# A change to a kernel

A Trainium2 kernel in raw Bass. Each change is traced through the code before it is run; then its result is given, and at the end why.

## The inputs

From the reference program:

~~~python
kernel_name = 'mk_recurrent_d1_jaxref_r4_9cc255'
~~~

The reference program's inputs, by name, type and shape:

~~~text
L0_attn_u: float32 [8, 1024, 256]
L0_attn_D: float32 [256]
L0_attn_Lambda_re: float32 [64]
L0_attn_Lambda_im: float32 [64]
L0_attn_log_dt: float32 [256]
L0_attn_W_re: float32 [256, 64]
L0_attn_W_im: float32 [256, 64]
L0_ffn_w_gate: float32 [704, 256]
L0_ffn_w_up: float32 [704, 256]
L0_ffn_w_down: float32 [256, 704]
~~~

## The kernel

This version passes the check below. Parts that the changes do not touch are left out, as marked.

~~~python
from contextlib import ExitStack
import numpy as np
import concourse.bass as bass
from concourse import mybir
F32 = mybir.dt.float32
F16 = mybir.dt.float16
BF16 = mybir.dt.bfloat16
U32 = mybir.dt.uint32
ALU = mybir.AluOpType
ACT = mybir.ActivationFunctionType
AX_X = mybir.AxisListType.X
AX_XY = mybir.AxisListType.XY
RMAX = bass.bass_isa.ReduceOp.max
P = 128
SEQS, LSEQ, H = 8, 1024, 256
NT = SEQS * LSEQ // P
NP = NT // 2
BPS = LSEQ // P
TAPS = 128
NS = 64
I = 704
BLK = 16
NB = I // BLK
XB = H // BLK
KT = H // P
NC = 2 * (NB + XB)
RT = (I + P - 1) // P
NC11 = 2 * I // P
JO, JI = 8, 2
C4 = 4
NQ = H // C4
G8 = 8
EPS = 1e-5
TINY = 1e-12
SHRINK = 1.0 + 2.0 ** -22
XS = 2.0 ** 11
CS = 2.0 ** 8
MAGIC = 1.5 * 2.0 ** 23
SQ = 0.15625 * 2.0 ** 22
C0 = 1.375 * 2.0 ** 22
EXPONENT = 0x7F800000
class Steps:
    def __init__(self, eng, sem):
        self.eng, self.sem, self.n = eng, sem, 0
    def mark(self, ins):
        ins.then_inc(self.sem, 1)
        self.n = self.n + 1
        return ins
    def settle(self, upto=None):
        self.eng.wait_ge(self.sem, self.n if upto is None else upto)
def after(eng, sem, value):
    if not isinstance(value, int) or value > 0:
        eng.wait_ge(sem, value)
def build(nc, u, u_rev, D, Lre, Lim, logdt, Wre, Wim, wg, wu, wd, out):
    kpad = nc.dram_tensor("kpad", (H, 2, 3 * P), F16)
# ... lines 56 to 58 left out
    with ExitStack() as ctx:
        ctx.enter_context(nc.allow_non_contiguous_dma(reason="a small load of D"))
        def sb(name, shape, dt):
            return ctx.enter_context(nc.sbuf_tensor(name, shape, dt))
        def sem(name):
            return ctx.enter_context(nc.semaphore(name))
        xh = sb("xh", [P, NQ, 2, NT, C4], F16)
        gbuf = sb("gbuf", [P, NT, H], F32)
# ... lines 67 to 72 left out
        con = sb("con", [P, 8], F32)
# ... lines 74 to 76 left out
        def carve(words):
            used[0] += words
            assert used[0] <= 14336
            return work[:, used[0] - words:used[0]]
# ... lines 81 to 85 left out
        LATE = used[0]
# ... lines 87 to 94 left out
        by_blk = [v.rearrange("p (c k) -> p c k", k=BLK) for v in vb]
        d_bf, r_f16 = (rbuf.bitcast(dt).rearrange("p (c k) -> p c k", k=BLK) for dt in (BF16, F16))
        su = [0]
        def small(words):
            su[0] += words
            assert su[0] <= 864
            return sm[:, su[0] - words:su[0]]
        HB, XH = slice(0, 2 * NB), slice(2 * NB, NC)
        bm, s_, rs, fl = (small(NC) for _ in range(4))
        shi = small(NC).bitcast(BF16).rearrange("p (c i) -> p c i", i=JI)
        slo = small(NC).bitcast(F16).rearrange("p (c i) -> p c i", i=JI)
        mt, p2, ti = small(2), small(2), small(2)
        gsc = [small(2) for _ in range(2)]
        rs_c, nm_c = small(NT), small(NT)
        fin = [carved.rearrange("p (t h) -> p t h", t=4) for carved in (xT_words, xhl_words)]
        ps = ctx.enter_context(nc.psum_tensor("ps", [P, 4096], F32))
        p_gu = ps[:, 0:2 * I]
        p_hT = ps[:, 1536:1536 + I].bitcast(F16).rearrange("p (c t) -> p c t", c=NC11)
        p_hT2 = ps[:, 0:I].bitcast(F16).rearrange("p (c t) -> p c t", c=NC11)
        p_dn2 = ps[:, 3072:3072 + H]
        p_dn = ps[:, 2560:3072].rearrange("p (t h) -> p t h", t=2)
        p_cv = ps[:, 3072:3584].rearrange("p (c t) -> p c t", c=G8)
        p_xT = ps[:, 3584:4096].bitcast(F16).rearrange("p (t c k) -> p t c k", t=2, c=4)
        yv = xh[:, :, :, :, :].rearrange("p q a t c -> p (q a t c)").bitcast(F32).rearrange(
            "p (q t c) -> p q t c", q=NQ, t=NT)
        def by_four(tiles):
            return tiles.rearrange("p t (q c) -> p t q c", c=C4)
        def x_part(part, g):
            return xh[:, :, part, bass.ds(g * 4, 4), :].rearrange("p q t c -> p t q c")
        s_small = sem("s_small")
# ... lines 125 to 129 left out
        dve_n = sem("dve_n")
# ... lines 131 to 172 left out
        nm_ok = sem("nm_ok")
        fl_ok = sem("fl_ok")
        ln_ok = sem("ln_ok")
        a_xs = sem("a_xs")
        a_hi = sem("a_hi")
        a_lv = sem("a_lv")
        x_in = [sem(f"x_in{i}") for i in range(2)]
        x_n = sem("x_n")
        x_r = sem("x_r")
        x_hl = sem("x_hl")
        x_tp = sem("x_tp")
        x_tc = sem("x_tc")
        t_in = [sem(f"t_in{i}") for i in range(2)]
        cv_h = sem("cv_h")
        cv_e = sem("cv_e")
        gu_p = sem("gu_p")
        sg_a = sem("sg_a")
        h_v = sem("h_v")
        v_v = sem("v_v")
        sq_a = sem("sq_a")
        p2_v = sem("p2_v")
        gs_a = sem("gs_a")
        s_v = sem("s_v")
        sh_a = sem("sh_a")
        hl_v = sem("hl_v")
        hT_p = sem("hT_p")
        hT_a = sem("hT_a")
        dn_p = sem("dn_p")
        g_a = sem("g_a")
        f_in = [sem(f"f_in{i}") for i in range(2)]
        f_p = sem("f_p")
# ... lines 204 to 206 left out
        RW = RT * H
        WW = 2 * RW + 2 * I
        scr, late = [0], [LATE - 1024]
        def scratch(words):
            scr[0] += words
            assert scr[0] <= LATE - 1024
            return work[:, scr[0] - words:scr[0]]
        def lasting(words):
            late[0] += words
            assert late[0] <= LATE
            return work[:, late[0] - words:late[0]]
# ... lines 218 to 237 left out
        mxi, mxo, mp2, minv = (lasting(4) for _ in range(4))
# ... lines 239 to 250 left out
        W_MATS = ((0, nbk), (nbk, 2 * nbk), (2 * nbk, WW // BLK))
        W_COLS = (slice(0, RW), slice(RW, 2 * RW), slice(2 * RW, WW))
# ... lines 253 to 259 left out
        def by_block(words, b0, b1):
            sc = wrs[:, b0:b1].rearrange("p (b k) -> p b k", k=1).to_broadcast([P, b1 - b0, BLK])
            return words.rearrange("p (b k) -> p b k", k=BLK), sc
        def part_of(cols, out, part, width, scale):
            q = r_f16[:, cols, :].rearrange("p (t b) k -> p t (b k)", b=width // BLK)
            o = out[:, :, part * width:(part + 1) * width]
            sc = scale[:, cols, :].rearrange("p c (o i) -> p c o i", o=1)
            return q, o, sc.to_broadcast([P, cols.stop - cols.start, JO, JI])
        def columns(x, ch):
            return slice(0 if ch else 2 * NB, NC if x else 2 * NB)
        def pieces(x, ch):
            c = columns(x, ch)
            if not ch:
                return [c]
            middle = NC // 2 if x else NB
            return [slice(0, middle), slice(middle, c.stop)]
        def pieces_before(it):
            return 2 * it + 1 if not isinstance(it, int) or it > 0 else it + 2
        C_GATE, C_FLOOR, C_DOWN, C_CONV, C_ROUND = range(5)
# ... lines 279 to 288 left out
        NF = NT // 4
        S_CONV, S_OUT = NP // 4, NP // 4 * 3
        PEEL = 4
        FIRST = (NP - 2 - S_OUT) * 2 + 2
        @block.sync
        def _(sp):
            def load_x(p, par):
                after(sp, x_r, p - 1)
                sp.dma_start(xin[1 - par], u_t[:, bass.ds(p * 2, 2), :]).then_inc(x_in[par], 16)
# ... lines 298 to 324 left out
            def store_filter():
                sp.wait_ge(k_split, 2)
                for part, src in enumerate((kh, kl)):
                    for a in range(8):
                        sp.dma_start(
                            bass.AP(kpad, part * 3 * P + P - 1 + 16 * a, [[16 * 6 * P, 16], [6 * P, 16], [1, 16]]),
                            src[16 * a:16 * a + 16, :].rearrange("p (g b) -> p g b", b=16)).then_inc(k_dram, 16)
            def load_t(n, par):
                after(sp, cv_h, n - 1)
                sp.dma_start(tpl[par], bass.AP(kpad, n * (4 * 6 * P), [[1, P], [3 * P, 8], [1, 2 * P]])
                             ).then_inc(t_in[par], 16)
            def final_in(n, par):
                sp.dma_start(fin[par], u_t[:, bass.ds(n * 4, 4), :]).then_inc(f_in[par], 16)
            def final_out(n, par):
                sp.wait_ge(f_m[par], n // 2 * 16 + 16)
                sp.dma_start(out_t[:, 4 * n:4 * n + 4, :], gbuf[:, 4 * n:4 * n + 4, :]).then_inc(f_out, 16)
# ... lines 341 to 363 left out
            for it in range(S_OUT, NP - 1):
# ... lines 365 to 367 left out
                if it == NP - 2:
                    sp.wait_ge(x_tp, NP)
                    final_in(FIRST + 1, 1)
                    sp.wait_ge(gu_p, NT)
                    final_in(FIRST, 0)
                for par in range(2):
                    final_out(n + par, par)
            for n, (par, t0, t1) in enumerate(((0, 0, 4), (1, 0, 3), (1, 3, 4))):
                sp.wait_ge(f_l, n + 1)
                tile = 4 * (FIRST + par)
                sp.dma_start(out_t[:, tile + t0:tile + t1, :], fin[par][:, t0:t1, :]).then_inc(f_out, 16)
            sp.wait_ge(f_out, 16 * (FIRST + 3))
        @block.gpsimd
        def _(pool):
            own = Steps(pool, pool_n)
            nc.gpsimd.memset(dk, 0.0).then_inc(s_const, 1)
            for t in (id16[:], id32):
                own.mark(nc.gpsimd.memset(t, 0.0))
                own.settle()
                own.mark(nc.gpsimd.affine_select(out=t, in_=t, compare_op=ALU.not_equal, fill=1.0, base=0,
                                                 pattern=[[-1, P]], channel_multiplier=1))
            own.mark(nc.gpsimd.memset(flip, 0.0))
            own.settle()
            own.mark(nc.gpsimd.affine_select(out=flip, in_=flip, compare_op=ALU.not_equal, fill=1.0, base=1 - P,
                                             pattern=[[1, P]], channel_multiplier=1))
            nc.gpsimd.memset(zero, 0.0).then_inc(k_zero, 1)
            pool.wait_ge(k_zero, 1)
            def final(n, par):
                pool.wait_ge(g_a, n * 4 + 4)
                pool.wait_ge(cv_e, H // G8)
                gc = by_four(gbuf[:, 4 * n:4 * n + 4, :])
                yc = yv[:, :, 4 * n:4 * n + 4, :].rearrange("p q t c -> p t q c")
                nc.gpsimd.tensor_tensor(gc, gc, yc, ALU.mult).then_inc(f_p, 1)
                pool.wait_ge(f_p, n + 1)
                after(pool, f_m[par], n // 2 * 16)
                nc.gpsimd.dma_start(gbuf[:, 4 * n:4 * n + 4, :], u_t[:, 4 * n:4 * n + 4, :], accum_op=ALU.add
                                    ).then_inc(f_m[par], 16)
            pool.wait_ge(w_blk, 1)
            for words, b0, b1 in ((w_gu, 0, 2 * nbk), (w_dn, 2 * nbk, WW // BLK)):
                q, sc = by_block(words, b0, b1)
                nc.gpsimd.tensor_tensor(q, q, sc, ALU.mult).then_inc(w_v, 1)
            pool.wait_ge(w_max, 1)
            nc.gpsimd.partition_all_reduce(mxo[:, 0:3], mxi[:, 0:3], P, RMAX).then_inc(w_all, 1)
            pool.wait_ge(k_wt, 1)
            pool.wait_ge(k_sin, 4)
            for m in range(2):
                rows = uu[:, 16 + 8 * m:24 + 8 * m, :]
                own.mark(nc.gpsimd.tensor_tensor(rows, rows, wt[:, m, :].rearrange("p (o h) -> p o h", o=1)
                                                 .to_broadcast([P, 8, H]), ALU.mult))
            own.settle()
            nc.gpsimd.tensor_tensor(uu[:, 16:24, :], uu[:, 16:24, :], uu[:, 24:32, :], ALU.add).then_inc(k_aw, 1)
            for n, cols in enumerate((slice(0, RW), slice(2 * RW, WW))):
                pool.wait_ge(w_e, n + 1)
                own.mark(nc.gpsimd.tensor_tensor(wraw[:, cols], we[n], wraw[:, cols], ALU.subtract))
                own.settle()
                nc.gpsimd.tensor_tensor(wraw[:, cols], we[n], wraw[:, cols], ALU.subtract).then_inc(w_rp, 1)
            pool.wait_ge(k_af, 1)
            nc.gpsimd.memset(sd_lo[:, :, I:RT * P], 0.0).then_inc(w_pad, 1)
            pool.wait_ge(w_sc, 1)
            pool.wait_ge(w_rp, 2)
            q, sc = by_block(w_dn, 2 * nbk, WW // BLK)
            nc.gpsimd.tensor_tensor(q, q, sc, ALU.mult).then_inc(w_d, 1)
            pool.wait_ge(k_max, 1)
            nc.gpsimd.partition_all_reduce(mxo[:, 3:4], mxi[:, 3:4], P, RMAX).then_inc(k_all, 1)
            for n in range(FIRST):
                final(n, n % 2)
        @block.scalar
        def _(act):
            def a_scale(g):
                for t in range(4):
                    tile = gbuf[:, bass.ds(g * 4 + t, 1), :].rearrange("p o h -> p (o h)")
                    ins = nc.scalar.activation(tile, tile, ACT.Identity, scale=rs_c[:, bass.ds(g * 4 + t, 1)],
                                               bias=nm_c[:, bass.ds(g * 4 + t, 1)])
                ins.then_inc(a_xs, 1)
            def a_high(g, count):
                act.wait_ge(a_xs, count)
                act.wait_ge(k_max, 1)
                nc.scalar.activation(x_part(0, g), by_four(gbuf[:, bass.ds(g * 4, 4), :]), ACT.Copy).then_inc(a_hi, 1)
            def x_norm(p, par):
                act.wait_ge(x_in[par], (p - par) * 8 + 16)
                for t in range(2):
                    tile = xin[1 - par][:, t, :]
                    ins = nc.scalar.activation(tile, tile, ACT.Identity, scale=rstd[:, bass.ds(p * 2 + t, 1)],
                                               bias=nmr[:, bass.ds(p * 2 + t, 1)])
                ins.then_inc(x_n, 1)
            def x_copy(p, par):
                act.wait_ge(x_tp, p + 1)
                after(act, gu_p, p * 2 - 2)
                nc.scalar.copy(xT[par], p_xT).then_inc(x_tc, 1)
            def h_copy(n, par, src=p_hT):
                act.wait_ge(hT_p, n + 1)
                after(act, dn_p, n - 1)
                nc.scalar.copy(hT[par], src).then_inc(hT_a, 1)
            def silu_gate(m):
                act.wait_ge(gu_p, m + 1)
                after(act, h_v, m)
                nc.scalar.activation(sg, p_gu[:, 0:I], ACT.Silu, scale=con[:, C_GATE:C_GATE + 1]).then_inc(sg_a, 1)
            def silu_out(n, t, par, src=None):
                act.wait_ge(dn_p, n + 1)
                nc.scalar.activation(gbuf[:, bass.ds(n, 1), :].rearrange("p o h -> p (o h)"),
                                     p_dn[:, t, :] if src is None else src, ACT.Silu,
                                     scale=gsc[par][:, t:t + 1]).then_inc(g_a, 1)
            def square(it, pp, x, ch):
                after(act, hl_v, it - 1)
                after(act, x_hl, it * 2 + 4 if x else 2 * NP)
                for n, c in enumerate(pieces(x, ch)):
                    act.wait_ge(v_v, pieces_before(it) + (n + 1))
                    nc.scalar.activation(d_bf[:, c], by_blk[pp][:, c], ACT.Square,
                                         scale=float(SQ ** 0.5)).then_inc(sq_a, 1)
            def down_scale(p, par):
                act.wait_ge(p2_v, p + 1)
                after(act, g_a, p * 2 - 2)
                nc.scalar.activation(gsc[par], p2, ACT.Copy, scale=con[:, C_DOWN:C_DOWN + 1]).then_inc(gs_a, 1)
            def scale_hi(it, x, ch):
                cols = columns(x, ch)
                act.wait_ge(s_v, it + 3)
                after(act, x_hl, it * 2 + 4 if x else 2 * NP)
                after(act, hl_v, it - 1)
                s2 = s_[:, cols].rearrange("p (c i) -> p c i", i=1).to_broadcast([P, cols.stop - cols.start, JI])
                nc.scalar.activation(shi[:, cols, :], s2, ACT.Copy, scale=XS).then_inc(sh_a, 1)
            def y_copy(c8):
                act.wait_ge(cv_h, c8 * 2 + 2)
                nc.scalar.activation(yv[:, bass.ds(c8 * 2, 2), :, :],
                                     p_cv.rearrange("p (a c) t -> p a t c", a=2), ACT.Copy,
                                     scale=con[:, C_CONV:C_CONV + 1]).then_inc(cv_e, 1)
            def step(it, par, x, xt, xn, gu, ch, td, a2=False, cv=False):
                if td:
                    h_copy(it * 2 - 4, 0)
                if a2:
                    a_scale(it * 2)
                if gu:
                    silu_gate(it * 2)
                square(it, 1 - par, x, ch)
                if ch:
                    down_scale(it - 1, 1 - par)
                if gu:
                    scale_hi(it, x, ch)
                if td:
                    if a2:
                        act.wait_ge(a_lv, it * 2 - 2)
                    silu_out(it * 2 - 4, 0, par)
                if cv:
                    y_copy(it * 2 - 2 * S_CONV)
                if td:
                    h_copy(it * 2 - 3, 1)
                if a2:
                    a_high(it * 2, it + (NT // 8 + 1))
                    a_high(it * 2 + 1, it + (NT // 8 + 1))
                if gu:
                    silu_gate(it * 2 + 1)
                if xt:
                    x_copy(it + 1, 1 - par)
                if xn:
                    x_norm(it + 3, 1 - par)
                if td:
                    silu_out(it * 2 - 3, 1, par)
                if cv:
                    y_copy(it * 2 - 2 * S_CONV + 1)
            act.wait_ge(s_small, 16 * 5)
            nc.scalar.activation(dt, dt, ACT.Exp).then_inc(k_exp, 1)
            nc.scalar.activation(lre, lre, ACT.Exp).then_inc(k_exp, 1)
            act.wait_ge(k_log, 1)
            for r in range(8):
                ins = nc.scalar.activation(uu[:, 24 + r, :], ang, ACT.Identity, scale=float(16 * r), bias=phi[:, 2:3])
            ins.then_inc(k_row4, 1)
            for i in range(4):
                act.wait_ge(*((k_row, i + 1) if i < 3 else (k_row4, 1)))
                nc.scalar.activation(kk[:, 8 * i:8 * i + 8, :], uu[:, 8 * i:8 * i + 8, :], ACT.Identity,
                                     bias=phi[:, 3:4]).then_inc(k_turn, 1)
# ... lines 537 to 541 left out
            for r, m in rows:
                nc.scalar.activation(kk[:, r, :], lgm, ACT.Exp, scale=float(m)).then_inc(k_sin, 1)
            act.wait_ge(w_v, 2)
            for d, cols in zip(w_d16, W_COLS):
                nc.scalar.activation(d, wraw[:, cols], ACT.Square, scale=float(SQ ** 0.5)).then_inc(w_sq, 1)
            act.wait_ge(w_sq, 3)
            for n, d in enumerate((w_d16[0], w_d16[2])):
# ... lines 549 to 565 left out
            def weights_out(n0, n1):
                for n in range(n0, n1, 2):
                    act.wait_ge(w_tr, n + 1)
                    src, dst = w_out[n]
                    nc.scalar.copy(dst, src).then_inc(w_ca, 1)
# ... lines 571 to 603 left out
        def _(dve):
            own = Steps(dve, dve_n)
            V = nc.vector
            def a_low(g):
                dve.wait_ge(a_hi, g + 1)
                V.tensor_tensor(x_part(1, g), by_four(gbuf[:, bass.ds(g * 4, 4), :]), x_part(0, g), ALU.subtract
                                ).then_inc(a_lv, 1)
            def scales(it, pp, x, ch):
                cols = columns(x, ch)
                if x:
                    dve.wait_ge(x_n, it + 3)
                if ch:
                    dve.wait_ge(h_v, it * 2)
                own.mark(V.tensor_reduce(bm[:, cols], by_blk[pp][:, cols], AX_X, ALU.max,
                                         apply_absolute_value=True))
                after(dve, sh_a, it)
                own.settle()
                own.mark(V.scalar_tensor_tensor(rs[:, cols], bm[:, cols], SHRINK / 6.0, fl[:, cols], ALU.mult, ALU.max))
                rs_done = own.n
                ins = V.scalar_tensor_tensor(s_[:, cols], bm[:, cols], 1.0 / 6.0, fl[:, cols], ALU.mult, ALU.max)
                own.mark(ins) if ch else ins.then_inc(s_v, 1)
                own.settle(rs_done)
                own.mark(V.reciprocal(rs[:, cols], rs[:, cols]))
            def inverse(pp, x, ch):
                own.settle()
                for c in pieces(x, ch):
                    v = by_blk[pp][:, c]
                    sc = rs[:, c].rearrange("p (c k) -> p c k", k=1).to_broadcast([P, c.stop - c.start, BLK])
                    V.tensor_tensor(v, v, sc, ALU.mult).then_inc(v_v, 1)
            def h_largest(it):
                own.settle()
                after(dve, gs_a, it - 1)
                own.mark(V.tensor_reduce(mt, s_[:, HB].rearrange("p (t b) -> p t b", t=2), AX_X, ALU.max))
                own.settle()
                V.tensor_scalar(p2.bitcast(U32), mt.bitcast(U32), EXPONENT, None, ALU.bitwise_and).then_inc(p2_v, 1)
            def h_normalise(it):
                dve.wait_ge(p2_v, it)
                own.mark(V.reciprocal(ti, p2))
                own.settle()
                sh = s_[:, HB].rearrange("p (t b) -> p t b", t=2)
                return V.tensor_tensor(sh, sh, ti.rearrange("p (t o) -> p t o", o=1).to_broadcast([P, 2, NB]), ALU.mult)
            def twice(cols):
                return s_[:, cols].rearrange("p (c i) -> p c i", i=1).to_broadcast([P, cols.stop - cols.start, JI])
            def scale_hi(cols):
                own.settle()
                own.mark(V.tensor_scalar(shi[:, cols, :], twice(cols), XS, None, ALU.mult))
                own.settle()
            def scale_lo(cols):
                own.mark(V.scalar_tensor_tensor(slo[:, cols, :], twice(cols), XS, shi[:, cols, :], ALU.mult, ALU.subtract))
            def round_a(it, pp, n, c):
                dve.wait_ge(sq_a, pieces_before(it) + (n + 1))
                v = by_blk[pp][:, c]
                own.mark(V.scalar_tensor_tensor(v, d_bf[:, c], C0, v, ALU.add, ALU.subtract))
            def round_b(pp, c, seen):
                own.settle(seen)
                return V.scalar_tensor_tensor(r_f16[:, c], d_bf[:, c], C0, by_blk[pp][:, c], ALU.add, ALU.subtract)
            def x_parts(p, par):
                dve.wait_ge(x_r, p + 1)
                after(dve, x_tp, p - 1)
                for part, scale in enumerate((shi, slo)):
                    q, o, sc = part_of(XH, xhl[par], part, H, scale)
                    V.tensor_tensor(o, q, sc, ALU.mult).then_inc(x_hl, 1)
            def x_first(p):
                scales(p - 2, 1 - p, True, False)
                inverse(1 - p, True, False)
            def x_second(p):
                dve.wait_ge(s_v, p + 1)
                scale_hi(XH)
                scale_lo(XH)
                round_a(p - 2, 1 - p, 0, XH)
                round_b(1 - p, XH, own.n).then_inc(x_r, 1)
                own.settle()
            def h_mult(m, t, par):
                dve.wait_ge(sg_a, m + 1)
                V.tensor_tensor(vb[par][:, I * t:I * t + I], sg, p_gu[:, I:2 * I], ALU.mult).then_inc(h_v, 1)
            def h_parts(p, par, only=(0, 1)):
                own.settle()
                after(dve, hT_p, p * 2 - 2)
                t0, t1 = only[0], only[-1] + 1
                for part, scale in enumerate((shi, slo)):
                    q, o, sc = part_of(slice(NB * t0, NB * t1), hilo[par][:, t0:t1], part, I, scale)
                    ins = V.tensor_tensor(o, q, sc, ALU.mult)
                    own.mark(ins) if part == 0 else ins.then_inc(hl_v, 1)
            own.mark(V.memset(fl[:, XH], TINY))
            own.mark(V.memset(fl[:, HB], 0.0))
# ... lines 689 to 727 left out
            def statistics(i):
                dve.wait_ge(s_xa[i], 16)
                for t in range(NT // 4 * i, NT // 4 * (i + 1)):
                    own.mark(V.bn_stats(stt[:, t * 6:t * 6 + 6], gbuf[:, t, :]))
# ... lines 732 to 742 left out
            own.settle()
            V.tensor_tensor(va, va, rq, ALU.add).then_inc(v_ok, 1)
            def powers(cols):
                own.mark(V.tensor_scalar(mxo[:, cols], mxo[:, cols], 1e-30, None, ALU.max))
                own.settle()
                own.mark(V.tensor_scalar(mp2[:, cols].bitcast(U32), mxo[:, cols].bitcast(U32), EXPONENT, None,
                                         ALU.bitwise_and))
                own.settle()
                own.mark(V.reciprocal(minv[:, cols], mp2[:, cols]))
            dve.wait_ge(w_all, 1)
            dve.wait_ge(w_max, 1)
            powers(slice(0, 3))
            own.mark(V.tensor_scalar(con[:, C_GATE:C_GATE + 1], mp2[:, 0:1], XS ** -2, None, ALU.mult))
            own.settle()
            own.mark(V.tensor_scalar(con[:, C_FLOOR:C_FLOOR + 1], minv[:, 1:2], TINY * XS ** 2, None, ALU.mult))
            own.mark(V.tensor_scalar(con[:, C_DOWN:C_DOWN + 1], mp2[:, 1:2], mp2[:, 2:3], XS ** -4, ALU.mult, ALU.mult))
            dve.wait_ge(w_v, 2)
            for m, (a, b) in enumerate(W_MATS):
                ins = V.tensor_scalar(wrs[:, a:b], wbm[:, a:b], minv[:, m:m + 1], XS, ALU.mult, ALU.mult)
                own.mark(ins) if m < 2 else ins.then_inc(w_sc, 1)
            dve.wait_ge(q_ok, 1)
            own.mark(V.reciprocal(rq, sq0))
# ... lines 765 to 776 left out
            dve.wait_ge(rn_ok, 1)
            V.tensor_scalar(nm_c, rn_r[:, NT:2 * NT], CS, None, ALU.mult).then_inc(nm_ok, 1)
            dve.wait_ge(fl_ok, 1)
            own.mark(V.tensor_copy(rstd[:], ps[:, 0:NT]))
            V.tensor_copy(nmr[:], ps[:, NT:2 * NT]).then_inc(ln_ok, 1)
            dve.wait_ge(k_aw, 1)
            a1 = uu[:, 16:24, :]
# ... lines 784 to 810 left out
            for m, (lo, src, hi) in enumerate(((gu_lo[0], wraw[:, W_COLS[0]], gu_hi[0]),
                                               (gu_lo[1], wraw[:, W_COLS[1]], gu_hi[1]),
                                               (dn_lo, dn_src, dn_hi[0]))):
                dve.wait_ge(w_h, m + 1)
                V.tensor_tensor(lo, src, hi, ALU.subtract).then_inc(w_lo, 1)
                if m == 0:
                    x_first(1)
            def weights_out(n0, n1):
                for n in range(n0, n1, 2):
                    dve.wait_ge(w_tr, n + 1)
                    src, dst = w_out[n]
                    V.tensor_copy(dst, src).then_inc(w_cp, 1)
            weights_out(0, 8)
            x_second(1)
# ... lines 825 to 828 left out
            def split_filter():
                dve.wait_ge(k_all, 1)
                powers(slice(3, 4))
                own.settle()
                V.tensor_scalar(con[:, C_CONV:C_CONV + 1], mp2[:, 3:4], 1.0 / (XS * CS), None, ALU.mult).then_inc(con_ok, 1)
                own.mark(V.tensor_scalar(kt, kt, minv[:, 3:4], XS, ALU.mult, ALU.mult))
                own.settle()
                V.tensor_copy(kh, kt).then_inc(k_split, 1)
                dve.wait_ge(k_split, 1)
                V.tensor_tensor(kl, kt, kh, ALU.subtract).then_inc(k_split, 1)
            def step(it, par, x, gu, ch, a2=False):
                pp = 1 - par
                cols, parted = columns(x, ch), pieces(x, ch)
                scales(it, pp, x, ch)
                inverse(pp, x, ch)
                if ch:
                    h_largest(it)
                if gu:
                    h_mult(it * 2, 0, par)
                if ch:
                    h_normalise(it).then_inc(s_v, 1)
                for n, c in enumerate(parted):
                    round_a(it, pp, n, c)
                dve.wait_ge(s_v, it + 3)
                dve.wait_ge(sh_a, it + 1)
                scale_lo(cols)
                last = round_b(pp, cols, own.n - 1)
                if x:
                    last.then_inc(x_r, 1)
                else:
                    own.mark(last)
                if ch:
                    if x:
                        dve.wait_ge(x_r, it + 3)
                    h_parts(it - 1, pp)
                if x:
                    own.settle()
                    x_parts(it + 2, par)
                if a2:
                    a_low(it * 2)
                    a_low(it * 2 + 1)
                if gu:
                    h_mult(it * 2 + 1, 1, par)
            own.mark(V.tensor_scalar(fl[:, HB], fl[:, HB], con[:, C_FLOOR:C_FLOOR + 1], None, ALU.add))
            own.settle()
            dve.wait_ge(k_free, 4)
# ... lines 875 to 879 left out
            own.settle()
            V.tensor_reduce(mxi[:, 3:4], kt, AX_X, ALU.max, apply_absolute_value=True).then_inc(k_max, 1)
            for it in range(PEEL):
                start = own.n
# ... lines 884 to 887 left out
            def loop(s0, s1, a2):
                start = own.n
                with dve.Fori(0, (s1 - s0) // 2) as q:
                    for par in range(2):
                        own.n = q * (2 * per_step) + (start + par * per_step)
                        step(q * 2 + (s0 + par), par, True, True, True, a2)
                own.n = start + per_step * (s1 - s0)
# ... lines 895 to 919 left out
        def _(pe):
            T = nc.tensor
# ... lines 922 to 932 left out
            for g in range(16):
                last = T.matmul(ps[:, 256 * g:256 * g + 256],
                                amat[:, :, g], fmat[:, :, g], start=True, stop=True)
                if g % 4 == 3:
                    last.then_inc(k_mm, 1)
            pe.wait_ge(k_free, 4)
            for n in range(8):
                mat, part, k = n // 4, n // 2 % 2, n % 2
                pe.wait_ge((w_h, w_lo)[part], mat + 1)
                src = (st_hi, st_lo)[part].rearrange("p (m t k c) -> p m t k c", m=2, t=RT, k=KT)
                dst = ps[:, 512 * n:512 * n + I // 2].bitcast(F16)
                for t in range(RT):
                    w = min(P, I - t * P)
                    last = T.transpose(dst[:, t * P:t * P + w], src[0:w, mat, t, k, :], id16[0:w, 0:w])
                last.then_inc(w_tr, 1)
            pe.wait_ge(w_pad, 1)
            for n in range(5):
                sem_out, count = (w_ca, n // 2 + 1) if n % 2 else (w_cp, n // 2 + 1)
                pe.wait_ge(sem_out, count)
                pe.wait_ge(*((w_h, 4) if n < 3 else (w_lo, 3)))
                src, c0, chunks = (sd_hi, 4 * n, NC11) if n < 3 else (sd_lo, 4 * (n - 3), RT)
                dst = ps[:, 512 * n:512 * n + 512].bitcast(F16).rearrange("p (c h) -> p c h", h=H)
                for c in range(c0, min(c0 + 4, chunks)):
                    for t in range(2):
                        last = T.transpose(dst[:, c - c0, t * P:t * P + P], src[:, t, c * P:c * P + P], id16[:])
                last.then_inc(w_tr, 1)
            pe.wait_ge(w_cp, 7)
            pe.wait_ge(w_ca, 6)
            def x_transpose(p, par):
                pe.wait_ge(x_hl, p * 2 + 2)
                after(pe, x_tc, p)
                for t in range(2):
                    for c in range(4):
                        last = T.transpose(p_xT[:, t, c, :], xhl[par][:, t, c * P:c * P + P], id16[:])
                last.then_inc(x_tp, 1)
            def gate_up(m, t, par, first):
                if first is not None:
                    pe.wait_ge(x_tc, first)
                after(pe, h_v, m)
                spans = [(0, 512), (512, 1024), (1024, 2 * I)]
                todo = [(0, 0), (0, 1), (1, 0), (1, 1), (2, 0), (3, 0)]
                for n, (c, part) in enumerate(todo):
                    for a, b in spans:
                        last = T.matmul(p_gu[:, a:b], xT[par][:, t, c, :], wgu[:, part, c % 2, a:b],
                                        start=(n == 0), stop=(n == len(todo) - 1))
                last.then_inc(gu_p, 1)
            def h_transpose(n, t, par, dst=p_hT):
                after(pe, hT_a, n if dst is p_hT else n - 1)
                for c in range(NC11):
                    last = T.transpose(dst[:, c, :], hilo[par][:, t, c * P:c * P + P], id16[:])
                last.then_inc(hT_p, 1)
            def down(n, t, dst=None):
                dst = p_dn[:, t, :] if dst is None else dst
                pe.wait_ge(hT_a, n + 1)
                if dst is not p_dn2:
                    after(pe, g_a, n - 1)
                for c in range(NC11):
                    T.matmul(dst, hT[t][:, c, :], wdh[:, c, :], start=(c == 0), stop=False)
                for c in range(RT):
                    last = T.matmul(dst, hT[t][:, c, :], wdl[:, c, :], start=False, stop=(c == RT - 1))
                last.then_inc(dn_p, 1)
            def conv(c8, half):
                pe.wait_ge(t_in[half], c8 * 16 + 16)
                if half == 0:
                    after(pe, cv_e, c8)
                for c in range(4):
                    col = xh[:, bass.ds(c8 * 2 + half, 1), :, :, c].rearrange("p q a t -> p (q a) t")
                    dst = p_cv[:, 4 * half + c, :]
                    dst1 = dst.rearrange("p (s b) -> p s b", b=BPS)[:, :, 1:BPS]
                    for n, (tp, xp) in enumerate(((0, 0), (0, 1), (1, 0))):
                        T.matmul(dst, tpl[half][:, 2 * c + tp, 0:P], col[:, xp, :],
                                 start=(n == 0), stop=False)
                    for n, (tp, xp) in enumerate(((0, 0), (0, 1), (1, 0))):
                        before = col[:, xp, :].rearrange("p (s b) -> p s b", b=BPS)[:, :, 0:BPS - 1]
                        last = T.matmul(dst1, tpl[half][:, 2 * c + tp, P:2 * P], before, start=False, stop=(n == 2))
                last.then_inc(cv_h, 1)
            def step(it, par, x, gu, td, cv=False):
                if td:
                    pe.wait_ge(hl_v, it - 1)
                    h_transpose(it * 2 - 4, 0, par)
                if gu:
                    gate_up(it * 2, 0, par, it + 1)
                if td:
                    down(it * 2 - 4, 0)
                if cv:
                    pe.wait_ge(a_lv, NT // 4)
                    conv(it * 2 - 2 * S_CONV, 0)
                    conv(it * 2 - 2 * S_CONV, 1)
                if td:
                    h_transpose(it * 2 - 3, 1, par)
                if x:
                    x_transpose(it + 1, 1 - par)
                if gu:
                    gate_up(it * 2 + 1, 1, par, None)
                if td:
                    down(it * 2 - 3, 1)
                if cv:
                    conv(it * 2 - 2 * S_CONV + 1, 0)
                    conv(it * 2 - 2 * S_CONV + 1, 1)
# ... lines 1032 to 1046 left out
            for t in range(2):
                pe.wait_ge(hl_v, NP + t)
                h_transpose(NT - 2 + t, t, 1, (p_hT, p_hT2)[t])
            for t in range(2):
                down(NT - 2 + t, t, (None, p_dn2)[t])
_INS = ["L0_attn_u", "L0_attn_D", "L0_attn_Lambda_re", "L0_attn_Lambda_im", "L0_attn_log_dt", "L0_attn_W_re",
        "L0_attn_W_im", "L0_ffn_w_gate", "L0_ffn_w_up", "L0_ffn_w_down"]
def kernel(**inputs):
# ... lines 1055 to 1061 left out
    for name in _INS:
        a = arrays[name]
        args.append(nc.dram_tensor(name, a.shape, mybir.dt.from_np(a.dtype), kind="ExternalInput").ap())
    arrays["u_rev"] = rev
    args.insert(1, nc.dram_tensor("u_rev", rev.shape, F32, kind="ExternalInput").ap())
    out = nc.dram_tensor("out", (SEQS, LSEQ, H), F32, kind="ExternalOutput").ap()
# ... lines 1068 to 1071 left out
~~~

## The check

Each version is built for the chip and then run in the instruction-level simulator with its race detector on. The run must end, and the outputs must be finite and agree with the reference within bounds. A version can fail by a data race, a semaphore race, a deadlock, NaN or inf, wrong values, a read of memory that it has not written, or a refusal by the build. The simulator fills memory that was never written with NaN and refuses most reads of bytes that still belong to an earlier tile.

## Change 1, to the kernel above

~~~diff
--- before.py
+++ after.py
@@ -6,6 +6,7 @@
 F16 = mybir.dt.float16
 BF16 = mybir.dt.bfloat16
 U32 = mybir.dt.uint32
+I32 = mybir.dt.int32
 ALU = mybir.AluOpType
 ACT = mybir.ActivationFunctionType
 AX_X = mybir.AxisListType.X
@@ -39,6 +40,8 @@
 SQ = 0.15625 * 2.0 ** 22
 C0 = 1.375 * 2.0 ** 22
 EXPONENT = 0x7F800000
+EXP1 = 2.0 ** 23
+HALF_Q = H // C4 // 2
 class Steps:
     def __init__(self, eng, sem):
         self.eng, self.sem, self.n = eng, sem, 0
@@ -101,14 +104,16 @@
             return sm[:, su[0] - words:su[0]]
         HB, XH = slice(0, 2 * NB), slice(2 * NB, NC)
         bm, s_, rs, fl = (small(NC) for _ in range(4))
+        b6 = rs
         shi = small(NC).bitcast(BF16).rearrange("p (c i) -> p c i", i=JI)
         slo = small(NC).bitcast(F16).rearrange("p (c i) -> p c i", i=JI)
-        mt, p2, ti = small(2), small(2), small(2)
+        mt, p2, ti, ei = small(2), small(2), small(2), small(2)
         gsc = [small(2) for _ in range(2)]
         rs_c, nm_c = small(NT), small(NT)
         fin = [carved.rearrange("p (t h) -> p t h", t=4) for carved in (xT_words, xhl_words)]
         ps = ctx.enter_context(nc.psum_tensor("ps", [P, 4096], F32))
         p_gu = ps[:, 0:2 * I]
+        rs_p = ps[:, 2 * I:2 * I + NC]
         p_hT = ps[:, 1536:1536 + I].bitcast(F16).rearrange("p (c t) -> p c t", c=NC11)
         p_hT2 = ps[:, 0:I].bitcast(F16).rearrange("p (c t) -> p c t", c=NC11)
         p_dn2 = ps[:, 3072:3072 + H]
@@ -176,6 +181,7 @@
         a_xs = sem("a_xs")
         a_hi = sem("a_hi")
         a_lv = sem("a_lv")
+        a_lp = sem("a_lp")
         x_in = [sem(f"x_in{i}") for i in range(2)]
         x_n = sem("x_n")
         x_r = sem("x_r")
@@ -192,8 +198,8 @@
         sq_a = sem("sq_a")
         p2_v = sem("p2_v")
         gs_a = sem("gs_a")
-        s_v = sem("s_v")
-        sh_a = sem("sh_a")
+        b6_v = sem("b6_v")
+        tb_p = sem("tb_p")
         hl_v = sem("hl_v")
         hT_p = sem("hT_p")
         hT_a = sem("hT_a")
@@ -392,13 +398,44 @@
                                              pattern=[[1, P]], channel_multiplier=1))
             nc.gpsimd.memset(zero, 0.0).then_inc(k_zero, 1)
             pool.wait_ge(k_zero, 1)
-            def final(n, par):
+            def tables(it, x, ch):
+                cols = columns(x, ch)
+                pool.wait_ge(b6_v, it + 1)
+                after(pool, hl_v, it - 1)
+                pool.wait_ge(x_hl, it * 2 + 4 if x else 2 * NP)
+                if ch:
+                    own.mark(nc.gpsimd.tensor_scalar(ei.bitcast(I32), mt.bitcast(I32), 1.0 / EXP1, None, ALU.mult))
+                if x:
+                    own.mark(nc.gpsimd.tensor_scalar(s_[:, XH], b6[:, XH], XS, None, ALU.mult))
+                if ch:
+                    own.settle()
+                    own.mark(nc.gpsimd.tensor_scalar(ti.bitcast(I32), ei.bitcast(I32), -EXP1, (254 + 11) * EXP1,
+                                                     ALU.mult, ALU.add))
+                    own.settle()
+                    own.mark(nc.gpsimd.tensor_tensor(
+                        s_[:, HB].rearrange("p (t b) -> p t b", t=2), b6[:, HB].rearrange("p (t b) -> p t b", t=2),
+                        ti.rearrange("p (t o) -> p t o", o=1).to_broadcast([P, 2, NB]), ALU.mult))
+                own.settle()
+                s2 = s_[:, cols].rearrange("p (c i) -> p c i", i=1).to_broadcast([P, cols.stop - cols.start, JI])
+                own.mark(nc.gpsimd.tensor_copy(shi[:, cols, :], s2))
+                own.settle()
+                nc.gpsimd.tensor_tensor(slo[:, cols, :], s2, shi[:, cols, :], ALU.subtract).then_inc(tb_p, 1)
+                if ch:
+                    after(pool, gs_a, it - 1)
+                    nc.gpsimd.tensor_scalar(p2.bitcast(I32), ei.bitcast(I32), EXP1, None, ALU.mult).then_inc(p2_v, 1)
+            def a_low(g):
+                pool.wait_ge(a_hi, g + 1)
+                nc.gpsimd.tensor_tensor(x_part(1, g), by_four(gbuf[:, 4 * g:4 * g + 4, :]), x_part(0, g), ALU.subtract
+                                        ).then_inc(a_lp, 1)
+            def gated(n, half):
+                q0 = HALF_Q * half
                 pool.wait_ge(g_a, n * 4 + 4)
-                pool.wait_ge(cv_e, H // G8)
-                gc = by_four(gbuf[:, 4 * n:4 * n + 4, :])
-                yc = yv[:, :, 4 * n:4 * n + 4, :].rearrange("p q t c -> p t q c")
+                pool.wait_ge(cv_e, H // G8 // 2 * (half + 1))
+                gc = by_four(gbuf[:, 4 * n:4 * n + 4, :])[:, :, q0:q0 + HALF_Q, :]
+                yc = yv[:, q0:q0 + HALF_Q, 4 * n:4 * n + 4, :].rearrange("p q t c -> p t q c")
                 nc.gpsimd.tensor_tensor(gc, gc, yc, ALU.mult).then_inc(f_p, 1)
-                pool.wait_ge(f_p, n + 1)
+            def add_input(n, par, products):
+                pool.wait_ge(f_p, products)
                 after(pool, f_m[par], n // 2 * 16)
                 nc.gpsimd.dma_start(gbuf[:, 4 * n:4 * n + 4, :], u_t[:, 4 * n:4 * n + 4, :], accum_op=ALU.add
                                     ).then_inc(f_m[par], 16)
@@ -429,8 +466,31 @@
             nc.gpsimd.tensor_tensor(q, q, sc, ALU.mult).then_inc(w_d, 1)
             pool.wait_ge(k_max, 1)
             nc.gpsimd.partition_all_reduce(mxo[:, 3:4], mxi[:, 3:4], P, RMAX).then_inc(k_all, 1)
-            for n in range(FIRST):
-                final(n, n % 2)
+            todo = [(n, half) for half in range(2) for n in range(FIRST)]
+            made = 0
+            for it in range(NP):
+                tables(it, it < NP - 2, it >= 1)
+                if it < NP - 2:
+                    pool.wait_ge(x_hl, 2 * (it + 3))
+                else:
+                    pool.wait_ge(hl_v, it)
+                if it < S_CONV:
+                    pool.wait_ge(a_lv, it + 1)
+                    a_low(it * 2)
+                ready = [] if it < S_CONV + 8 else [
+                    (n, half) for n, half in todo
+                    if 4 * n + 3 <= it * 2 - 5 and (half == 0 or it >= S_OUT) and (half == 0 or (n, 0) not in todo)]
+                for n, half in sorted(ready, key=lambda job: (-job[1], job[0]))[0:2 if it < S_OUT else 3]:
+                    gated(n, half)
+                    todo.remove((n, half))
+                    made += 1
+                    if half:
+                        add_input(n, n % 2, made)
+            for n, half in sorted(todo):
+                gated(n, half)
+                made += 1
+                if half:
+                    add_input(n, n % 2, made)
         @block.scalar
         def _(act):
             def a_scale(g):
@@ -478,13 +538,6 @@
                 act.wait_ge(p2_v, p + 1)
                 after(act, g_a, p * 2 - 2)
                 nc.scalar.activation(gsc[par], p2, ACT.Copy, scale=con[:, C_DOWN:C_DOWN + 1]).then_inc(gs_a, 1)
-            def scale_hi(it, x, ch):
-                cols = columns(x, ch)
-                act.wait_ge(s_v, it + 3)
-                after(act, x_hl, it * 2 + 4 if x else 2 * NP)
-                after(act, hl_v, it - 1)
-                s2 = s_[:, cols].rearrange("p (c i) -> p c i", i=1).to_broadcast([P, cols.stop - cols.start, JI])
-                nc.scalar.activation(shi[:, cols, :], s2, ACT.Copy, scale=XS).then_inc(sh_a, 1)
             def y_copy(c8):
                 act.wait_ge(cv_h, c8 * 2 + 2)
                 nc.scalar.activation(yv[:, bass.ds(c8 * 2, 2), :, :],
@@ -500,11 +553,12 @@
                 square(it, 1 - par, x, ch)
                 if ch:
                     down_scale(it - 1, 1 - par)
-                if gu:
-                    scale_hi(it, x, ch)
+                if xn:
+                    x_norm(it + 3, 1 - par)
                 if td:
                     if a2:
-                        act.wait_ge(a_lv, it * 2 - 2)
+                        act.wait_ge(a_lv, it - 1)
+                        act.wait_ge(a_lp, it - 1)
                     silu_out(it * 2 - 4, 0, par)
                 if cv:
                     y_copy(it * 2 - 2 * S_CONV)
@@ -517,8 +571,6 @@
                     silu_gate(it * 2 + 1)
                 if xt:
                     x_copy(it + 1, 1 - par)
-                if xn:
-                    x_norm(it + 3, 1 - par)
                 if td:
                     silu_out(it * 2 - 3, 1, par)
                 if cv:
@@ -616,15 +668,29 @@
                     dve.wait_ge(h_v, it * 2)
                 own.mark(V.tensor_reduce(bm[:, cols], by_blk[pp][:, cols], AX_X, ALU.max,
                                          apply_absolute_value=True))
-                after(dve, sh_a, it)
-                own.settle()
-                own.mark(V.scalar_tensor_tensor(rs[:, cols], bm[:, cols], SHRINK / 6.0, fl[:, cols], ALU.mult, ALU.max))
-                rs_done = own.n
-                ins = V.scalar_tensor_tensor(s_[:, cols], bm[:, cols], 1.0 / 6.0, fl[:, cols], ALU.mult, ALU.max)
-                own.mark(ins) if ch else ins.then_inc(s_v, 1)
-                own.settle(rs_done)
-                own.mark(V.reciprocal(rs[:, cols], rs[:, cols]))
-            def inverse(pp, x, ch):
+                own.settle()
+                own.mark(V.scalar_tensor_tensor(s_[:, cols], bm[:, cols], SHRINK / 6.0, fl[:, cols], ALU.mult, ALU.max))
+                own.settle()
+                own.mark(V.reciprocal(rs[:, cols], s_[:, cols]))
+            def scales_and_largest(it, pp, x, ch):
+                cols = columns(x, ch)
+                if x:
+                    dve.wait_ge(x_n, it + 3)
+                if ch:
+                    dve.wait_ge(h_v, it * 2)
+                own.mark(V.tensor_reduce(bm[:, cols], by_blk[pp][:, cols], AX_X, ALU.max,
+                                         apply_absolute_value=True))
+                own.settle()
+                ins = V.scalar_tensor_tensor(b6[:, cols], bm[:, cols], SHRINK / 6.0, fl[:, cols], ALU.mult, ALU.max)
+                if ch:
+                    own.mark(ins)
+                    own.settle()
+                    V.tensor_reduce(mt, b6[:, HB].rearrange("p (t b) -> p t b", t=2), AX_X, ALU.max).then_inc(b6_v, 1)
+                else:
+                    ins.then_inc(b6_v, 1)
+                    dve.wait_ge(b6_v, it + 1)
+                own.mark(V.reciprocal(rs_p[:, cols], b6[:, cols]))
+            def inverse(pp, x, ch, rs=rs):
                 own.settle()
                 for c in pieces(x, ch):
                     v = by_blk[pp][:, c]
@@ -667,7 +733,6 @@
                 scales(p - 2, 1 - p, True, False)
                 inverse(1 - p, True, False)
             def x_second(p):
-                dve.wait_ge(s_v, p + 1)
                 scale_hi(XH)
                 scale_lo(XH)
                 round_a(p - 2, 1 - p, 0, XH)
@@ -752,10 +817,10 @@
             dve.wait_ge(w_all, 1)
             dve.wait_ge(w_max, 1)
             powers(slice(0, 3))
-            own.mark(V.tensor_scalar(con[:, C_GATE:C_GATE + 1], mp2[:, 0:1], XS ** -2, None, ALU.mult))
-            own.settle()
-            own.mark(V.tensor_scalar(con[:, C_FLOOR:C_FLOOR + 1], minv[:, 1:2], TINY * XS ** 2, None, ALU.mult))
-            own.mark(V.tensor_scalar(con[:, C_DOWN:C_DOWN + 1], mp2[:, 1:2], mp2[:, 2:3], XS ** -4, ALU.mult, ALU.mult))
+            own.mark(V.tensor_scalar(con[:, C_GATE:C_GATE + 1], mp2[:, 0:1], XS ** -2 / SHRINK, None, ALU.mult))
+            own.settle()
+            own.mark(V.tensor_scalar(con[:, C_FLOOR:C_FLOOR + 1], minv[:, 1:2], TINY * XS ** 2 * SHRINK, None, ALU.mult))
+            own.mark(V.tensor_scalar(con[:, C_DOWN:C_DOWN + 1], mp2[:, 1:2], mp2[:, 2:3], (XS * XS * SHRINK) ** -2, ALU.mult, ALU.mult))
             dve.wait_ge(w_v, 2)
             for m, (a, b) in enumerate(W_MATS):
                 ins = V.tensor_scalar(wrs[:, a:b], wbm[:, a:b], minv[:, m:m + 1], XS, ALU.mult, ALU.mult)
@@ -839,20 +904,14 @@
             def step(it, par, x, gu, ch, a2=False):
                 pp = 1 - par
                 cols, parted = columns(x, ch), pieces(x, ch)
-                scales(it, pp, x, ch)
-                inverse(pp, x, ch)
-                if ch:
-                    h_largest(it)
+                scales_and_largest(it, pp, x, ch)
+                inverse(pp, x, ch, rs_p)
                 if gu:
                     h_mult(it * 2, 0, par)
-                if ch:
-                    h_normalise(it).then_inc(s_v, 1)
                 for n, c in enumerate(parted):
                     round_a(it, pp, n, c)
-                dve.wait_ge(s_v, it + 3)
-                dve.wait_ge(sh_a, it + 1)
-                scale_lo(cols)
-                last = round_b(pp, cols, own.n - 1)
+                last = round_b(pp, cols, own.n)
+                dve.wait_ge(tb_p, it + 1)
                 if x:
                     last.then_inc(x_r, 1)
                 else:
@@ -865,7 +924,6 @@
                     own.settle()
                     x_parts(it + 2, par)
                 if a2:
-                    a_low(it * 2)
                     a_low(it * 2 + 1)
                 if gu:
                     h_mult(it * 2 + 1, 1, par)
@@ -1015,7 +1073,8 @@
                 if td:
                     down(it * 2 - 4, 0)
                 if cv:
-                    pe.wait_ge(a_lv, NT // 4)
+                    pe.wait_ge(a_lv, NT // 8)
+                    pe.wait_ge(a_lp, NT // 8)
                     conv(it * 2 - 2 * S_CONV, 0)
                     conv(it * 2 - 2 * S_CONV, 1)
                 if td:
~~~

### Trace

1. Hunks in order.
   - Constants I32, EXP1, HALF_Q are added.
   - `b6 = rs` is an alias; `ei` adds 2 words; `rs_p = ps[:, 2 * I:2 * I + NC]` is new PSUM.
   - Semaphores a_lp, b6_v and tb_p are added; s_v and sh_a go.
   - Pool gains `tables`, `a_low`, `gated`, `add_input` and a 32-trip loop (ei, ti, s_, shi, slo, p2, xh, gbuf).
   - ACT loses `scale_hi`; `x_norm` moves earlier; the a_lv wait becomes a_lv plus a_lp.
   - DVE: `scales` is rewritten, `scales_and_largest` is new, `inverse` takes `rs_p`, and a tb_p wait replaces s_v/sh_a.
   - SHRINK enters C_GATE, C_FLOOR and C_DOWN. PE waits on a_lv and a_lp before conv.

2. Space in `sm`. NC = 2*(44+16) = 120. Six NC areas give 720; mt, p2, ti, ei give 8; gsc 4; rs_c and nm_c 128. The total is 860 words, and `assert su[0] <= 864` holds. One net semaphore is added.

3. Does the integer arithmetic give the right powers? `ei` holds the mt bits times 2^-23, the exponent field e or e+1 depending on rounding. `ti` has bits (265-ei)*2^23, so its value is 2^(138-ei); `p2` is 2^(ei-127). Their product is 2^11 = XS, whichever way ei rounded. Both fields are multiples of 2^23, exact in fp32, and 265-ei stays below 256 for ordinary magnitudes. All operands are SBUF, so GpSimd may touch them. `s_[:, XH]` is b6*XS, matching shi/slo without the old XS factor. SHRINK is divided out in the constants. No value fault appears.

4. Does Pool overwrite shi/slo too early? At it=0 `pool.wait_ge(x_hl, it * 2 + 4 ...)` needs 4, i.e. x_parts(0) and (1). At it=5 it needs 14, reached by x_parts(6) in step 4. At it=31 it needs 64, the final count. `after(pool, hl_v, it - 1)` at it=5 needs 4, reached by h_parts(3) in step 4. The old readers are finished.

5. Does DVE read the tables early, or overwrite b6 and mt under Pool? `dve.wait_ge(tb_p, it + 1)` stands before h_parts and x_parts. tb_p rises on the slo instruction, issued after `own.settle()` has covered every read of b6 and mt. DVE's next write of either is behind that wait. For p2, `after(pool, gs_a, it - 1)` protects down_scale(it-2), and down_scale(it-1) waits for p2_v = it; at it=1 that is the first increment. These close.

6. Is the a_low split consistent? NT=64, NP=32, S_CONV=8. DVE makes groups 1,3,...,15, so a_lv ends at 8; Pool makes 0,2,...,14, so a_lp ends at 8. PE waits for NT//8 = 8 of each. At it=2 ACT requires 1 and 1, so group 0 (tiles 0 to 3) is done before silu_out(0) overwrites tile 0. At it=7 it requires 6 and 6, so groups 0 to 11 are done before tile 10 is written. The peeled and looped call arguments are partly left out.

7. Does the Pool schedule deadlock? After tables(it) it waits for x_hl 2(it+3), raised by DVE in step it after tb_p it+1, which is already given. For it=30 and 31 it waits for hl_v 30 and 31, raised by h_parts(29) and (30). Half 0 jobs begin at it=16 with cv_e 16, which y_copy reaches in step 15; half 1 jobs begin at it=24 with cv_e 32, reached in step 23. At it=16 a job needs 4n+3 <= 27, all tiles already activated. FIRST=14, and `made` equals the f_p count at each add_input. The n order per parity is ascending, so the f_m thresholds of final_out hold. No cycle is found in the printed lines.

8. Moved x_norm: x_norm(it+3, 1-par) writes xin[par], whereas DVE step it works on by_blk[1-par]. Its load waits for x_r = it+2, given in step it-1. DVE's next read waits for x_n. This closes.

9. Now `rs_p`. p_gu is words 0 to 1407. rs_p is words 1408 to 1527. A bank is 512 words, so bank 2 is 1024 to 1535. rs_p shares no bytes with p_gu but lies in bank 2, together with the gate_up span (1024, 2*I). All 128 partitions are used by both, hence the same quadrants.

10. What orders PE and DVE on bank 2? Take it=5, m=10. PE `gate_up(10, ...)` waits for x_tc 6, given by x_copy(5) in ACT's step 4, and for `after(pe, h_v, m)`, h_v 10, given by h_mult(9), the last DVE instruction of step 4. It then issues six matmuls into 1024..1407 among its 18, and only afterwards raises gu_p. DVE in step 5 waits for x_n 8 and h_v 10, reduces, then issues `V.reciprocal(rs_p[:, cols], b6[:, cols])`, a write to bank 2. Next `inverse(pp, x, ch, rs_p)` reads it twice. DVE first depends on gate_up(10) at `dve.wait_ge(sg_a, m + 1)` in h_mult(10), after all three accesses.

11. Could another wait close it indirectly? x_n 8 comes from x_norm(7) in ACT step 4, before silu_gate(10), so it does not include gu_p 11. The own.settle calls cover DVE only. On PE, hl_v 4 and the hT_a waits for gate_up's predecessors do not include DVE's rs_p instructions of step 5. Neither direction is ordered. Step 0 has the same shape for gate_up(0), and the last gate step, it=31, waits for h_v 62 in the same way. Both engines are released by h_v 2*it, so temporal overlap is likely too.

12. Is sharing a bank harmful when bytes differ? The Trainium skill's page "PSUM — Partial Sum Buffer" states that a TensorE write with a VectorE read or write on one bank and quadrant raises PSUM_COLLISION even at disjoint columns, with wrong reads or dropped writes, and asks for guarding by bank. `start=True` clears only bits, so the stored reciprocals are not erased by that.

13. Do the retained PSUM uses rely on unordered bank sharing? p_dn has both t halves in bank 5: down(2it-3) waits for hT_a from an h_copy which ACT issues after silu_out(2it-4). The Trainium skill describes ScalarE as strict FIFO, so that pair is ordered. p_hT starts at 1536, bank 3, and p_xT is alone in bank 7. The unordered sharing is new with rs_p.

14. Weighing: the tables handshake, counts, space and integer encoding close. The fault is the bank 2 overlap between gate_up(2*it) and DVE's reciprocal/inverse, present from the first steps and unordered in every step. The remaining doubt is whether the detector counts disjoint bytes of one bank, since values would otherwise come out right. The forecast is a data race in the form of a PSUM bank conflict.

Verdict before the run: it fails with a data race (chance of passing: 30 in 100).

### Result

The version failed with a data race.

~~~text
PsumBankConflict: PSUM bank conflict (core 0): DVE WRITE(ps) and the earlier PE WRITE(ps) both use PSUM bank 2, partitions 0-31, and nothing orders them: the earlier instruction is PE instruction #129 and engine DVE is only synchronized with PE instructions through #103.
Prior Instruction I-3244 :  PE Matmult out=[dt.float32@ps_set+1024:[[4096, 128], [1, 384]]] in=[dt.float16@wgu_set+2432:[[5632, 128], [1, 384]], dt.float16@work_set+25984:[[28672, 128], [1, 128]]] start_tensor_calc=False stop_tensor_calc=True tile_size=(128, 128) tile_position=(0, 0)  update:S[gu_p]++1
Current Instruction I-2546 : DVE Reciprocal wait:S[b6_v]>=1 out=[dt.float32@ps_set+1496:[[4096, 128], [1, 32]]] in=[dt.float32@sm_set+328:[[864, 128], [1, 32]]]  update:S[dve_n]++1
~~~

## Trying a fix

Steps 9 to 11 found it: `ps_set+1024`, 384 words, is `gate_up`'s last span; DVE's `ps_set+1496` is 1408 plus 88, the `XH` start of `rs_p`. Every bank has another user; `bm`, idle once `b6` is computed, can hold the reciprocals in SBUF.

~~~diff
--- before.py
+++ after.py
@@ -114,5 +114,5 @@
         ps = ctx.enter_context(nc.psum_tensor("ps", [P, 4096], F32))
         p_gu = ps[:, 0:2 * I]
-        rs_p = ps[:, 2 * I:2 * I + NC]
+        rs_p = bm
         p_hT = ps[:, 1536:1536 + I].bitcast(F16).rearrange("p (c t) -> p c t", c=NC11)
         p_hT2 = ps[:, 0:I].bitcast(F16).rearrange("p (c t) -> p c t", c=NC11)
~~~

Reciprocals leave bank 2, and `sm` stays at 860 words. Before they overwrite `bm`, `own.settle` or the wait on `b6_v` completes its reader. Before the next `tensor_reduce` writes `bm`, `round_a` has waited for `sq_a`, which follows `v_v` of every piece in `inverse`. Pool reads `b6` and `mt`, never `bm`. No count changes. The remaining risk is a second fault in the Pool tables or a left-out line, hidden because the run stopped at iteration 0. Chance of passing: 84 in 100.

The patched version passed the check.

The pass confirms that with `rs_p = bm` no other fault shows in the check, the new Pool tables included; the version was not run on a chip. It is a cure: DVE no longer writes or reads bank 2 for the reciprocals, and no wait was added. It gives up the PSUM placement: both inputs of `inverse` are in SBUF again, where the second uses the read interface shared with GpSimd.

## Why change 1 failed

The deciding rule, in the message and on the Trainium skill's page "PSUM — Partial Sum Buffer", is that two engines on one bank and quadrant need an order even for different bytes. A chip raises PSUM_COLLISION if they overlap in time, and mostly drops the colliding VectorE write; that overlap was not run. Before the change `rs` held the reciprocals in SBUF, where TensorE has no write port; `b6 = rs` took that place.

The trace in hindsight. The forecast before the run was right, with the right cause. Steps 9 to 11 decided it, and they hold; step 11 also named step 0, where the message reports it.

Recounted and holding: 860 words of `sm`, exponent product 2^11, `FIRST` = 14, `cv_e` 16 after step 15.

The failing result settles step 14's doubt: the detector does count disjoint bytes of one bank. Steps 6 and 7 rest partly on call arguments left out; the patched version passed with those lines unchanged. The likely overlap in time (step 11) is not run.

To carry over. When a change puts a scratch area into the unused part of a PSUM bank that another engine uses in the same 32-partition quadrant, divide the word range by 512 and look for a wait that orders the two engines in each step, even where no bytes are shared.
